# A change to a kernel

A Trainium2 kernel in raw Bass. Each change is traced through the code before it is run; then its result is given, and at the end why.

## The inputs

The reference program's inputs, by name, type and shape:

~~~text
x: float32 [50000, 128]
src: int32 [25000]
dst: int32 [25000]
edge_weight: float32 [25000]
L0_gnn_W: float32 [128, 128]
L0_gnn_b: float32 [128]
L0_gnn_prelu_a: float32 [128]
L1_gnn_W: float32 [128, 128]
L1_gnn_b: float32 [128]
L2_gnn_W: float32 [128, 128]
L2_gnn_att_src: float32 [4, 32]
L2_gnn_att_dst: float32 [4, 32]
L2_gnn_gat_bias: float32 [128]
L2_gnn_bn_gamma: float32 [128]
L2_gnn_bn_beta: float32 [128]
L3_gnn_W_e: float32 [256, 256]
L3_gnn_b_e: float32 [256]
L3_gnn_W_n1: float32 [384, 256]
L3_gnn_b_n1: float32 [256]
L3_gnn_W_n2: float32 [256, 128]
L3_gnn_b_n2: float32 [128]
~~~

## The kernel

This version passes the check below. Parts that the changes do not touch are left out, as marked.

~~~python
import concourse.bass as bass
from concourse import mybir
from contextlib import ExitStack
F32 = mybir.dt.float32
I32 = mybir.dt.int32
F16 = mybir.dt.float16
ALU = mybir.AluOpType
ACT = mybir.ActivationFunctionType
AX = mybir.AxisListType
N, D = 50000, 128
E = 25000
H, C = 4, 32
SW = 2 * H
GW = 128 + SW
MW = 128 + H
EH = 256
EPT = 125
RW = EPT + 1
NT = E // EPT
HT = NT // 2
GT = 4
NGE = NT // GT
MIDDLE = 12
SLOTS = NT * RW
ROWS = N + SLOTS
NF = N // 128
MAIN = 128 * NF
TAIL = N - MAIN
XD = 4
XFULL = NF // XD
XG = XFULL + 2
# ... lines 32 to 37 stand in the diff
EPS = 1e-5
BIG = float(1 << 20)
LOW = -1e30
MAGIC = 12582912.0
def known(g):
    return isinstance(g, int)
def before(g, n):
    return known(g) and g < n
def there(g, n):
    return not known(g) or 0 <= g < n
def steps(eng, groups, depth, ahead, body, unroll=4):
    head = unroll * (-(-(depth - 1 + unroll) // unroll))
    main = head + unroll * ((groups - 1 - ahead - head) // unroll)
    for t in range(head):
        body(t, t % unroll)
    with eng.Fori(head // unroll, main // unroll) as i:
        for u in range(unroll):
            body(i * unroll + u, u)
    for t in range(main, groups + depth):
        body(t, t % unroll)
def straight(groups, depth, body, unroll=4):
    for t in range(groups + depth):
        body(t, t % unroll)
def landed(g, s, ring, dmas=1):
    if known(g):
        return 16 * dmas * (g // ring + 1)
    return (g - s) * (16 * dmas // ring) + 16 * dmas
def gate(kp, eng, sem, value):
    eng.wait_ge(sem, value)
    eng.sem_inc(kp.s_gate, 1)
class Mem:
    def __init__(self, nc, ctx, tag, marks=None, side=None):
        self.nc, self.ctx, self.tag, self.side = nc, ctx, tag, side
        self.marks = ctx if marks is None else marks
        self.sems = []
    def sb(self, name, shape, dt=F32):
        return self.ctx.enter_context(self.nc.sbuf_tensor(f"{self.tag}_{name}", shape, dt, side=self.side))
    def ps(self, name, shape):
# ... lines 76 to 82 left out
def main_rows(table, width):
    return table[0:MAIN, 0:width].rearrange("(p r) d -> p r d", p=128)
def state_rows(table, at=N):
    return table[at:at + SLOTS, :].rearrange("(p k) d -> p k d", p=RW)
def slot_rows(table, g):
    return table.rearrange("(p k) d -> p k d", p=RW)[:, bass.ds(g * GT, GT), :]
def wide_view(table, g):
    if known(g) and g == XFULL:
        return main_rows(table, 128)[:, XFULL * XD:NF, :]
    if known(g) and g == XFULL + 1:
        return table[MAIN:N, 0:128].rearrange("(p r) d -> p r d", r=1)
    return main_rows(table, 128)[:, bass.ds(g * XD, XD), :]
def wide_size(g):
    if known(g) and g == XFULL:
        return 128, NF - XFULL * XD
    if known(g) and g == XFULL + 1:
        return TAIL, 1
    return 128, XD
def wide_column(g, q):
    if known(g) and g == XFULL + 1:
        return NF
    return g * XD + q
def pair_size(t):
    if known(t) and 2 * t == XFULL - 1:
        return 128, NF - 2 * t * XD
    if known(t) and 2 * t == XFULL + 1:
        return TAIL, 1
# ... lines 110 to 113 left out
class Keep:
    def __init__(self, m):
        sb = m.sb
# ... lines 117 to 132 left out
        self.mask = sb("mask", [128, NF + 1])
# ... lines 134 to 136 left out
        self.w0 = sb("w0", [128, 128])
        self.w1t = sb("w1t", [128, 128])
        self.wg = sb("wg", [128, GW])
        self.b0 = sb("b0", [128, 1])
        self.nb0 = sb("nb0", [128, 1])
        self.b01 = sb("b01", [128, 1])
        self.oma = sb("oma", [128, 1])
        self.noma = sb("noma", [128, 1])
        self.low0 = sb("low0", [128, 1])
        self.b1 = sb("b1", [128, GT, 128])
        self.dinv2 = sb("dinv2", [RW, NT])
        self.bn = sb("bn", [128, 4])
        self.s_gate = m.sem("gate")
        self.s_gathered = m.ring("rows_gathered", 4)
        self.s_scattered = m.ring("rows_scattered", 4)
        self.s_bound = m.sem("bound_gathered")
        self.s_first_idx = m.sem("first_idx")
        self.s_copied = m.sem("x_copied")
        self.s_joined = m.sem("rtable_joined")
        self.gam = sb("gam", [128, 3])
        self.s_ge, self.s_gd = m.ring("g_loaded", 4), m.ring("own_g_loaded", 4)
        self.s_x2, self.e_x2 = m.ring("x2_loaded", 8), m.ring("e_x2_loaded", 4)
        self.gathered = [0] * 4
        self.scattered = [0] * 4
    def wide(self, m):
        self.S0 = m.sb("S0", [RW, NGE, GT * 128])
    def select(self, g, q):
        o = slice(q * RW, (q + 1) * RW)
        if known(g):
            return self.S0[:, g, o]
        return self.S0[:, bass.ds(g, 1), o].rearrange("p a e -> p (a e)")
    def rows(self, g):
        if known(g):
            return self.S0[:, g, :].rearrange("p (q d) -> p q d", q=GT)
        return self.S0[:, bass.ds(g, 1), :].rearrange("p a (q d) -> p (a q) d", q=GT)
    def later(self, m):
        self.SA = m.sb("SA", [RW, NT, SW])
        self.mr2 = m.sb("mr2", [128, NF + 1, 2])
        self.smr = m.sb("smr", [RW, NT, 2])
    def ahead(self, m):
        self.Xs = [m.sb(f"xs{i}", [RW, GT, XR]) for i in range(4)]
        self.Xd = [m.sb(f"xd{i}", [RW, GT, 128]) for i in range(4)]
        self.irs = [m.sb(f"irs{i}", [RW, GT], I32) for i in range(4)]
        self.ird = [m.sb(f"ird{i}", [RW, GT], I32) for i in range(4)]
    def counts(self, gathers, scatters, ring=4):
        before = list(self.gathered), list(self.scattered)
        for s in range(ring):
            uses = len(range(s, NGE, ring))
            self.gathered[s] += 16 * gathers * uses
            self.scattered[s] += 16 * scatters * uses
        return before
def phase_prep(nc, m, kp, T, a):
    sb, sem = m.sb, m.sem
    s_mem, s_iota, s_id = sem("memset"), sem("iota"), sem("ident")
    s_ld, s_w, s_f = sem("loads"), sem("weights"), sem("dve")
    s_ix = m.ring("early_index", 6)
    s_pe, s_act, s_rows = sem("pe"), sem("act"), sem("rows_stored")
    s_gam = sem("norm_vectors")
    Ei = sb("Ei", [HT, 2, RW + 1], I32)
    Si = sb("Si", [HT, 2, RW], I32)
    Wf = sb("Wf", [HT, 2, RW])
    eidi = sb("eidi", [HT, 2, RW + 1], I32)
    sloti = sb("sloti", [HT, 2, RW + 1], I32)
    Df = sb("Df", [HT, 2, RW + 1])
    Sf = sb("Sf", [HT, 2, RW])
    eid = sb("eid", [HT, 2, RW + 1])
    slot = sb("slot", [HT, 2, RW + 1])
    fl = sb("fl", [HT, 2, EPT])
    llf = sb("llf", [HT, 2, RW])
    v = sb("v", [HT, 3, 2, EPT])
    sc = sb("sc", [HT, 3, 2, EPT])
    zs = sb("zs", [HT, EPT])
    zr = sb("zr", [1, NT])
    row = sb("row", [1, 3, NT])
    rex = sb("rex", [1, 3, NT + 1])
    cx = sb("cx", [HT, 3, 2])
    tl = sb("tl", [HT, 2, RW])
    dinv = sb("dinv", [HT, 2, RW])
    sidxf = sb("sidxf", [HT, 2, RW])
    rst, rb = kp.rst, kp.rb
# ... lines 217 to 237 left out
    def _(pool):
# ... lines 239 to 258 left out
        pool.iota(sloti[:, :, :], [[HT * RW, 2], [1, RW + 1]], base=N, channel_multiplier=RW).then_inc(s_iota, 1)
        for g in (1, 2, 3):
            for w, (dst, idx) in enumerate(((kp.Xs[g], kp.irs[g]), (kp.Xd[g], kp.ird[g]))):
                pool.wait_ge(s_ix[2 * (g - 1) + w], 16 * GT)
                gather_rows(pool, dst, a["x"], idx, kp.s_gathered[g])
    @block.sync
    def _(sp):
# ... lines 266 to 287 left out
        for b in range(2):
            sp.dma_start(half(T["dr"], b), drs[:, b, :]).then_inc(s_rows, 16)
        sp.wait_ge(s_f, 5)
        for b in range(2):
            sp.dma_start(half(T["fm"], b), f5[:, b, 1:RW]).then_inc(s_rows, 16)
            sp.dma_start(half(T["f5"], b), f5[:, b, :]).then_inc(s_rows, 16)
            sp.dma_start(half(T["bm"], b), bm[:, b, :]).then_inc(s_rows, 16)
        sp.wait_ge(s_rows, 128)
        sp.wait_ge(s_gam, 48)
    @block.vector
    def _(dve):
# ... lines 299 to 371 left out
        done(dve.tensor_reduce(kp.wg[:, MW:GW], wtmp[:, 1, :].rearrange("p (h c) -> p h c", h=H), AX.X, ALU.add))
        done(dve.tensor_scalar(btf[:, :], bsf[:, :], N + (RW - 1) / 2.0, 1.0 / RW, ALU.subtract, ALU.mult))
# ... lines 374 to 376 left out
        dve.tensor_scalar(kp.bslot[:, :], btf[:, :], float(N * NT - N), None, ALU.subtract)
        done(dve.tensor_scalar(kp.brow[:, :], btf[:, :], float(N * NT), None, ALU.subtract))
    @block.scalar
    def _(act):
        for g in (1, 2, 3):
            for w, (idx, edge) in enumerate(((kp.irs[g], "src"), (kp.ird[g], "dst"))):
# ... lines 383 to 385 left out
        for i in range(EARLY):
            act.dma_start(piece(T["XR"], i)[:, 0:D], piece(a["x"], i)).then_inc(kp.s_copied, 16)
# ... lines 388 to 412 left out
def piece(table, i):
    return table[i * (N // PIECES):(i + 1) * (N // PIECES), :]
def gather_rows(pool, dst, table, idx, s_rows, lo=0, hi=D):
    for q in range(GT):
        pool.indirect_dma_start(dst[:, q, lo:hi], None, table,
                                bass.IndirectOffsetOnAxis(ap=idx[:, q:q + 1], axis=0)).then_inc(s_rows, 16)
def phase_hist(nc, m, kp, T, a):
    sb, sem = m.sb, m.sem
    NC = NF + 1
    ip = sb("ip", [RW, 128], F16)
    ir = sb("ir", [RW, NC], F16)
    nid = sb("nid", [128, NC])
    tri = sb("tri", [128, 128])
    k0 = sb("k0", [RW, NT])
    r0 = sb("r0", [RW, NT])
    ta = sb("ta", [RW, NT])
    tb = sb("tb", [RW, NT])
    pk = sb("pk", [RW, NT])
    rk = sb("rk", [RW, NT])
    A = [sb(f"a{i}", [RW, GT, 128], F16) for i in range(2)]
    B = [sb(f"b{i}", [RW, GT, NC], F16) for i in range(2)]
    nrk = sb("nrk", [RW, NT])
    sq = [sb(f"sq{i}", [RW, NC]) for i in range(2)]
    cnt = sb("cnt", [128, NC])
    cum = sb("cum", [128, NC])
    zn = sb("zn", [128, NC])
    tot = sb("tot", [128, 2])
    pre = sb("pre", [128, 3])
    t1 = sb("t1", [128, NC])
    c1 = sb("c1", [128, NC])
    sd = sb("sd", [128, NC])
    RT = sb("RT", [128, NC, 2])
    psH = m.ps("count", [128, 512])
    psP = m.ps("prefix", [128, 512])
    s_set, s_d, s_one, s_pe, s_pre, s_sd, s_st = (sem("constants"), sem("dve"), sem("one_hot"), sem("counted"), sem("prefix"),
                                                  sem("root"), sem("rtable_stored"))
    s_sq, s_oneb = sem("squared"), sem("one_hot_by_scalar")
    block = m.ctx.enter_context(nc.Block(no_gpsimd_drain=True))
    @block.gpsimd
    def _(pool):
        pool.iota(ip[:, :], [[1, 128]], base=0, channel_multiplier=0, allow_small_or_imprecise_dtypes=True).then_inc(s_set, 1)
        pool.iota(ir[:, :], [[1, NC]], base=0, channel_multiplier=0, allow_small_or_imprecise_dtypes=True).then_inc(s_set, 1)
        pool.memset(zn[:, :], 0.0).then_inc(s_set, 1)
        pool.iota(nid[:, 0:NF], [[1, NF]], base=0, channel_multiplier=NF, allow_small_or_imprecise_dtypes=True).then_inc(s_set, 1)
        pool.iota(nid[:, NF:NC], [[1, 1]], base=MAIN, channel_multiplier=1, allow_small_or_imprecise_dtypes=True).then_inc(s_set, 1)
        pool.affine_select(out=tri[:, :], in_=kp.ones[:, :], compare_op=ALU.is_ge, fill=0.0,
                           base=-1, pattern=[[1, 128]], channel_multiplier=-1).then_inc(s_set, 1)
        pool.wait_ge(kp.s_first_idx, 4)
        pool.wait_ge(s_one, NGE)
        gather_rows(pool, kp.Xs[0], a["x"], kp.irs[0], kp.s_gathered[0])
        gather_rows(pool, kp.Xd[0], a["x"], kp.ird[0], kp.s_gathered[0])
    @block.sync
    def _(sp):
        for i in range(EARLY, EARLY + MIDDLE):
            sp.dma_start(piece(T["XR"], i)[:, 0:128], piece(a["x"], i)).then_inc(kp.s_copied, 16)
        sp.wait_ge(s_d, 20)
        sp.dma_start(T["R"][0:MAIN, :].rearrange("(p r) c -> p r c", p=128), RT[:, 0:NF, :]).then_inc(s_st, 16)
        sp.dma_start(T["R"][MAIN:N, :], RT[0:TAIL, NF, :]).then_inc(s_st, 16)
        sp.wait_ge(s_st, 32)
    @block.vector
    def _(dve):
        n = [0]
        def done(ins):
            n[0] += 1
            ins.then_inc(s_d, 1)
            dve.wait_ge(s_d, n[0])
        dve.tensor_copy(kp.irs[0][:, :], kp.srci[:, 0:GT])
        dve.tensor_copy(kp.ird[0][:, :], kp.dsti[:, 0:GT]).then_inc(kp.s_first_idx, 4)
        done(dve.tensor_scalar(ta[:, :], kp.dcol[:, :], (NF - 1) / 2.0, 1.0 / NF, ALU.subtract, ALU.mult))
        done(dve.tensor_scalar(tb[:, :], ta[:, :], MAGIC, None, ALU.add))
        done(dve.tensor_scalar(k0[:, :], tb[:, :], MAGIC, None, ALU.subtract))
        dve.tensor_scalar(ta[:, :], k0[:, :], 128.0, None, ALU.is_ge)
        done(dve.scalar_tensor_tensor(r0[:, :], k0[:, :], -float(NF), kp.dcol[:, :], ALU.mult, ALU.add))
        dve.scalar_tensor_tensor(tb[:, :], r0[:, :], 128.0, ta[:, :], ALU.subtract, ALU.mult)
        done(dve.scalar_tensor_tensor(rk[:, :], r0[:, :], float(NF), ta[:, :], ALU.subtract, ALU.mult))
        dve.tensor_tensor(pk[:, :], k0[:, :], tb[:, :], ALU.add)
        done(dve.tensor_tensor(rk[:, :], r0[:, :], rk[:, :], ALU.subtract))
        dve.tensor_scalar(nrk[:, :], rk[:, :], -1.0, None, ALU.mult)
        done(dve.memset(pk[0:1, :], -1.0))
        dve.wait_ge(s_set, 6)
        def body(t, u):
            if there(t, NGE):
                r = u % 2
                if not before(t, 2):
                    dve.wait_ge(s_pe, t - 1)
                for q in range(GT):
                    k = bass.ds(t * GT + q, 1)
                    ins = dve.tensor_scalar(A[r][:, q, :], ip[:, :], pk[:, k], None, ALU.is_equal)
                    if q < GT - 1:
                        dve.tensor_scalar(B[r][:, q, :], ir[:, :], rk[:, k], None, ALU.is_equal)
                ins.then_inc(s_one, 1)
        steps(dve, NGE, 1, 0, body)
        dve.wait_ge(s_pe, NGE)
        done(dve.tensor_copy(cnt[:, :], psH[:, 0:NC]))
        dve.tensor_copy(tot[:, 1:2], cnt[:, NF:NC])
        done(dve.tensor_reduce(tot[:, 0:1], cnt[:, 0:NF], AX.X, ALU.add))
        dve.tensor_scalar(kp.mask[:, :], cnt[:, :], 0.0, None, ALU.is_equal)
        done(dve.tensor_scalar(c1[:, :], cnt[:, :], 1.0, None, ALU.add))
        dve.wait_ge(s_pre, 1)
        done(dve.tensor_copy(pre[:, :], psP[:, 0:3]))
        dve.tensor_tensor_scan(cum[:, 0:NF], zn[:, 0:NF], cnt[:, 0:NF], pre[:, 0:1], ALU.add, ALU.add)
        done(dve.scalar_tensor_tensor(cum[:, NF:NC], pre[:, 1:2], pre[:, 2:3], cnt[:, NF:NC], ALU.add, ALU.add))
        done(dve.tensor_scalar(t1[:, :], cum[:, :], 63.0, 1.0 / EPT, ALU.subtract, ALU.mult))
        done(dve.tensor_scalar(t1[:, :], t1[:, :], MAGIC, None, ALU.add))
        done(dve.tensor_scalar(t1[:, :], t1[:, :], MAGIC, 1.0 - EPT * NT, ALU.subtract, ALU.mult))
        done(dve.scalar_tensor_tensor(t1[:, :], cum[:, :], float(NT), t1[:, :], ALU.mult, ALU.add))
        done(dve.scalar_tensor_tensor(t1[:, :], t1[:, :], float(N), nid[:, :], ALU.add, ALU.subtract))
        done(dve.scalar_tensor_tensor(cum[:, :], t1[:, :], 1.0, kp.mask[:, :], ALU.mult, ALU.mult))
        done(dve.tensor_tensor(t1[:, :], t1[:, :], cum[:, :], ALU.subtract))
        dve.wait_ge(s_sd, 1)
        dve.reciprocal(RT[:, :, 1], sd[:, :])
        done(dve.tensor_tensor(RT[:, :, 0], t1[:, :], nid[:, :], ALU.add))
    @block.scalar
    def _(act):
        act.wait_ge(s_d, 7)
        act.wait_ge(s_set, 6)
        def body(t, u):
            if there(t, NGE):
                r = u % 2
                if not before(t, 2):
                    act.wait_ge(s_pe, t - 1)
                k = bass.ds(t * GT + GT - 1, 1)
                act.activation(sq[r][:, :], ir[:, :], ACT.Square, bias=nrk[:, k]).then_inc(s_sq, 1)
                gate(kp, act, s_sq, t + 1)
                act.activation(B[r][:, GT - 1, :], sq[r][:, :], ACT.Relu, bias=kp.ones[0:RW, 0:1], scale=-1.0).then_inc(s_oneb, 1)
        steps(act, NGE, 1, 0, body)
        act.wait_ge(s_d, 10)
        act.activation(sd[:, :], c1[:, :], ACT.Sqrt).then_inc(s_sd, 1)
    @block.tensor
    def _(pe):
        def body(t, u):
            if there(t, NGE):
                r = u % 2
                pe.wait_ge(s_one, t + 1)
                pe.wait_ge(s_oneb, t + 1)
                for q in range(GT):
                    first, final = known(t) and t == 0 and q == 0, known(t) and t == NGE - 1 and q == GT - 1
                    ins = pe.matmul(psH[:, 0:NC], A[r][:, q, :], B[r][:, q, :], start=first, stop=final)
                ins.then_inc(s_pe, 1)
        steps(pe, NGE, 1, 0, body)
        pe.wait_ge(s_d, 9)
        pe.matmul(psP[:, 0:2], tri[:, :], tot[:, :], start=True, stop=True)
        pe.matmul(psP[:, 2:3], kp.ones[:, :], tot[:, 0:1], start=True, stop=True).then_inc(s_pre, 1)
def phase_first(nc, m, kp, T, a):
    sb, sem = m.sb, m.sem
    X = [sb(f"x{i}", [128, XD, 128]) for i in range(8)]
    Hh = [sb(f"h{i}", [128, XD, 128]) for i in range(4)]
    HTr = [sb(f"ht{i}", [128, XD, 128]) for i in range(2)]
    Rp = [sb(f"rp{i}", [128, XD, 128]) for i in range(2)]
    Qp = [sb(f"qp{i}", [128, XD, 128]) for i in range(2)]
    ST = 2 * XD + 2 * GT
    st = [sb(f"st{i}", [128, ST, 6]) for i in range(2)]
# ... lines 565 to 570 left out
    Xs, Xd, irs, ird = kp.Xs, kp.Xd, kp.irs, kp.ird
# ... lines 572 to 578 left out
    AT = sb("at", [128, GT, RW])
# ... lines 580 to 591 left out
    s_set, s_st, s_mv, s_sd, s_rs, s_nb, s_h = (sem("scales_set"), sem("stats"), sem("meanvar"), sem("std"), sem("rstd"),
# ... lines 593 to 596 left out
    e_idx, s_rows, e_dr = kp.s_first_idx, kp.s_gathered, m.ring("e_drow_loaded", 2)
# ... lines 598 to 613 left out
        p, n = wide_size(g)
        return b[:, 0:n * p].rearrange("f (n p) -> f n p", n=n)
    def rowps(b, g):
        p, n = wide_size(g)
        return b[0:p, 0:n * 128].rearrange("p (n d) -> p n d", n=n)
    def complete(t, u):
        if known(t):
            return 16 * GT * sum(gathers(i) for i in range(u, t + 1, 4))
        return landed(t, u, 4, 2 * GT) + 16 * GT * (NR // 4)
    @block.sync
    def _(sp):
        def load(t, u):
            for h in range(2):
                g, s = 2 * t + h, 2 * u + h
                if there(g, XG):
                    if not before(g, 8):
                        gate(kp, sp, s_s1[s], landed(t - 4, u, 4))
                    sp.dma_start(cut(X[s], g), wide_view(a["x"], g)).then_inc(s_x[s], 16)
            if there(t, NGE):
                r = u % 2
                if not before(t, 2):
                    gate(kp, sp, e_s0, t - 1)
                sp.dma_start(dr[r][:, :].rearrange("p (k j) -> p k j", k=GT),
                             T["dr"][bass.ds(t * GT, GT), :].partition_broadcast(RW)).then_inc(e_dr[r], 16)
        load(0, 0)
        def body(t, u):
            load(t + 1, (u + 1) % 4)
            g2, u2 = t - 2, (u - 2) % 4
            for h in range(2):
                g, s = 2 * g2 + h, 2 * u2 + h
                if there(g, XG):
                    gate(kp, sp, s_x1, g + 1)
                    sp.dma_start(wide_view(T["XX"], g), cut(X[s], g)).then_inc(s_s1[s], 16)
                if h == 0 and there(g2, NGE):
                    gate(kp, sp, e_x1, g2 + 1)
                    sp.dma_start(state_rows(T["XX"])[:, bass.ds(g2 * GT, GT), :], Xo[u2 % 2][:, :, :]).then_inc(e_s1[u2 % 2], 16)
            late = PIECES - EARLY - MIDDLE
            if before(t, late):
                i = EARLY + MIDDLE + t
                sp.dma_start(piece(T["XR"], i)[:, 0:D], piece(a["x"], i)).then_inc(kp.s_copied, 16)
            if before(t, 13):
                for i in range(2 * t, min(2 * t + 2, PIECES)):
                    sp.dma_start(piece(T["XR"], i)[:, D:XR], piece(T["R"], i)).then_inc(kp.s_joined, 16)
        straight(NGE, 10, body)
        for s in range(8):
            sp.wait_ge(s_s1[s], 16 * len(range(s, XG, 8)))
        for s in range(2):
            sp.wait_ge(e_s1[s], 16 * len(range(s, NGE, 2)))
    @block.gpsimd
    def _(pool):
        def body(t, u):
            if not there(t, NGE):
                return
            gate(kp, pool, e_idx, t + 1)
            if not before(t, 4):
                gate(kp, pool, e_dd, t - 3)
            if not before(t, 4):
                gate(kp, pool, e_m, (t - 3) * GT)
            if before(t, NR):
                gather_rows(pool, Xs[u], T["R"], irs[u], s_rows[u], D, XR)
# ... lines 674 to 680 stand in the diff
            if known(t) and t == NR - 1:
                gate(kp, pool, kp.s_copied, 16 * PIECES)
                gate(kp, pool, kp.s_joined, 16 * PIECES)
        steps(pool, NGE, 10, 0, body)
    @block.vector
    def _(dve):
        def indices(g, s):
            if there(g, NGE) and not before(g, 4):
                dve.wait_ge(s_rows[s], complete(g - 4, s) + gathered[s])
                dve.tensor_copy(irs[s][:, :], kp.srci[:, bass.ds(g * GT, GT)])
                dve.tensor_copy(ird[s][:, :], kp.dsti[:, bass.ds(g * GT, GT)]).then_inc(e_idx, 1)
        for i in range(2):
            dve.memset(st[i][:, :, :], 1.0).then_inc(s_set, 1)
        dve.wait_ge(s_set, 2)
        def stats(t, u):
            r = u % 2
            for h in range(2):
                g = 2 * t + h
                if there(g, XG):
                    p, n = wide_size(g)
                    dve.wait_ge(s_x[2 * u + h], landed(t, u, 4))
                    for q in range(n):
                        dve.bn_stats(st[r][0:p, XD * h + q, :], X[2 * u + h][0:p, q, :])
            dve.wait_ge(s_rows[u], complete(t, u) + gathered[u])
            for w, x in enumerate((Xs[u], Xd[u])):
                for q in range(GT):
                    ins = dve.bn_stats(st[r][0:RW, 2 * XD + w * GT + q, :], x[:, q, 0:D])
            ins.then_inc(s_st, 1)
            cols = bass.ds(t * GT, GT)
            dve.tensor_copy(kp.idx[:, cols], Xs[u][:, :, D])
            dve.tensor_tensor(dd[r][:, :], Xs[u][:, :, D + 1], kp.dinvc[:, cols], ALU.mult).then_inc(e_dd, 1)
        def aggregate(t, u):
            r = u % 2
            gate(kp, dve, s_st, t + 1)
            dve.tensor_tensor(df[:, :], st[r][:, :, 1], st[r][:, :, 4], ALU.subtract).then_inc(s_df, 1)
            if not before(t, 2):
                dve.wait_ge(s_nb, t - 1)
                dve.wait_ge(e_bi, t - 1)
            dve.tensor_tensor(mv[r][:, :, 0], st[r][:, :, 1], st[r][:, :, 4], ALU.add)
            dve.tensor_tensor(mv[r][:, :, 1], st[r][:, :, 2], st[r][:, :, 5], ALU.add).then_inc(s_m2, 1)
            dve.wait_ge(s_df, t + 1)
            dve.scalar_tensor_tensor(dq[:, :], df[:, :], 32.0, df[:, :], ALU.mult, ALU.mult).then_inc(s_dq, 1)
# ... lines 723 to 725 left out
        def scale(t, u):
            r = u % 2
            p, n = pair_size(t)
            cols = bass.ds(t * GT, GT)
# ... lines 730 to 735 left out
            dve.tensor_tensor(sc[r][:, GT:2 * GT], rs[r][0:RW, 2 * XD + GT:ST], kp.dinv2[:, cols], ALU.mult).then_inc(e_sc, 1)
# ... lines 737 to 792 left out
    def _(act):
# ... lines 794 to 831 left out
        def edge_rows(g, s, q):
# ... lines 833 to 839 left out
            for w, (dst, x) in enumerate(((M[r], Xs[s]), (Hd[r], Xd[s]))):
                c = w * GT + q
                act.activation(dst[:, q, :], x[:, q, 0:D], ACT.Relu, bias=bi[r][:, c:c + 1],
                               scale=sc[r][:, c:c + 1]).then_inc((e_m, e_hd)[w], 1)
        def body(t, u):
# ... lines 845 to 861 left out
            if there(t, NGE):
                r = u % 2
                act.wait_ge(s_mv, t + 1)
                act.activation(sd[r][:, :], mv[r][:, :, 1], ACT.Sqrt, bias=kp.eps[:, 0:1], scale=1.0 / D).then_inc(s_sd, 1)
# ... lines 866 to 952 left out
def phase_second(nc, m, kp, T, a, so):
    sb, sem = m.sb, m.sem
    Xs = [sb(f"xs{i}", [RW, GT, 128]) for i in range(4)]
    Xp = [sb(f"xp{i}", [RW, GT, 128]) for i in range(4)]
    irs = [sb(f"irs{i}", [RW, GT], I32) for i in range(4)]
# ... lines 958 to 967 left out
    G = [sb(f"g{i}", [RW, GT, GW]) for i in range(4)]
# ... lines 969 to 972 left out
    s_idx, s_rows, s_xp = sem("idx_ready"), kp.s_gathered, m.ring("state_loaded", 4)
# ... lines 974 to 986 left out
    def _(sp):
        def load(g, s):
            if there(g, NGE):
# ... lines 990 to 992 left out
                sp.dma_start(Xp[s][:, :, :], state_rows(T["XX"])[:, bass.ds(g * GT, GT), :]).then_inc(s_xp[s], 16)
# ... lines 994 to 999 left out
        def body(t, u):
            g, s = t - 8, u
            if there(g, NGE):
                gate(kp, sp, s_ge, g + 1)
                sp.dma_start(slot_rows(T["G"], g), G[s][:, :, :]).then_inc(s_sg[s], 16)
# ... lines 1005 to 1007 left out
            if there(g, NGE):
                gate(kp, sp, s_x2, g + 1)
                sp.dma_start(state_rows(T["XX"], ROWS)[:, bass.ds(g * GT, GT), :], Xp[s][:, :, :]).then_inc(s_s2[s], 16)
# ... lines 1011 to 1015 left out
    def _(pool):
        def body(t, u):
            if there(t, NGE):
# ... lines 1019 to 1021 left out
                gather_rows(pool, Xs[u], T["XX"][0:ROWS, :], irs[u], s_rows[u])
# ... lines 1023 to 1026 left out
        for g in range(4):
            gather_rows(pool, so.Xs[g], T["XX"], kp.idx2[:, g * GT:(g + 1) * GT], s_rows[g])
    @block.vector
    def _(dve):
        def indices(g, s):
            if there(g, NGE):
                if not before(g, 4):
                    dve.wait_ge(s_rows[s], landed(g - 4, s, 4, GT) + gathered[s])
                dve.tensor_copy(irs[s][:, :], kp.idx[:, bass.ds(g * GT, GT)]).then_inc(s_idx, 1)
        for g in range(3):
            indices(g, g)
        dve.tensor_scalar(kp.idx2[:, :], kp.idx[:, :], float(N), float(SLOTS), ALU.is_ge, ALU.mult).then_inc(s_far, 1)
        dve.wait_ge(s_far, 1)
        dve.tensor_tensor(kp.idx2[:, :], kp.idx2[:, :], kp.idx[:, :], ALU.add).then_inc(s_far, 1)
        def body(t, u):
# ... lines 1042 to 1044 left out
            if there(t, NGE):
                dve.wait_ge(s_rows[u], landed(t, u, 4, GT) + gathered[u])
                dve.tensor_tensor(Xs[u][:, :, :], Xs[u][:, :, :], kp.b1[0:RW, :, :], ALU.subtract).then_inc(s_x1, 1)
# ... lines 1048 to 1052 left out
            if there(t, NGE):
                dve.wait_ge(s_x1, t + 1)
                for q in range(GT):
                    ins = dve.bn_stats(st[r][:, q, :], Xs[u][:, q, :])
# ... lines 1057 to 1080 left out
            if there(g8, NGE):
                dve.wait_ge(s_ge, g8 + 1)
                dve.tensor_copy(kp.SA[:, bass.ds(g8 * GT, GT), :], G[s8][:, :, 128:GW]).then_inc(s_sa, 1)
# ... lines 1084 to 1101 left out
    def _(act):
# ... lines 1103 to 1107 left out
        def body(t, u):
# ... lines 1109 to 1114 left out
            if there(g8, NGE):
# ... lines 1116 to 1119 left out
                act.activation(G[s8][:, :, :].rearrange("p (b q) w -> p b (q w)", b=2),
                               psG[0:RW, :].rearrange("p (b w) -> p b w", b=2)[:, :, 0:2 * GW], ACT.Copy).then_inc(s_ge, 1)
# ... lines 1122 to 1131 left out
            for q in range(GT):
# ... lines 1133 to 1137 left out
                if there(g1, NGE):
                    if q == 0 and not before(g1, 4):
                        act.wait_ge(s_a, g1 - 3)
                    row(rb, 0, M[s1], Xs[s1], q)
        steps(act, NGE, 9, 3, body)
    @block.tensor
    def _(pe):
# ... lines 1145 to 1153 left out
        def body(t, u):
# ... lines 1155 to 1174 left out
            if there(g7, NGE):
# ... lines 1176 to 1178 left out
                for q in range(GT):
                    o = 512 * (q // 2) + GW * (q % 2)
                    ins = pe.matmul(psG[0:RW, o:o + GW], HT2[r7][:, q, :], kp.wg[:, :], start=True, stop=True)
                ins.then_inc(s_g, 1)
        straight(NGE, 8, body)
class Sources:
    def __init__(self, m):
        self.Xs = [m.sb(f"xs{i}", [RW, GT, 128]) for i in range(4)]
# ... lines 1187 to 1194 left out
def load_g(kp, sp, T, lo, g, s):
    sp.dma_start(lo.Ge[s][:, :, :], slot_rows(T["GE"], g)).then_inc(kp.s_ge[s], 16)
    sp.dma_start(lo.Gd[s][:, :, :], slot_rows(T["G"], g)[:, :, 0:128]).then_inc(kp.s_gd[s], 16)
# ... lines 1198 to 1203 left out
def phase_project(nc, m, kp, T, a, sx, so):
    sb, sem = m.sb, m.sem
# ... lines 1206 to 1214 left out
    Xs = so.Xs
    irs = [sb(f"irs{i}", [RW, GT], I32) for i in range(4)]
# ... lines 1217 to 1220 left out
    Bd = sb("bd", [HT, 2, GW])
# ... lines 1222 to 1229 left out
    s_set, s_st, s_mv, s_sd, s_rc, s_rm, s_nb, s_h, s_n = (sem("scales_set"), sem("stats"), sem("meanvar"), sem("std"),
        sem("rstd"), sem("masked"), sem("bias"), sem("h"), sem("gram"))
    s_bd, s_b8, s_b8s, s_sa, s_sam = kp.s_bound, sem("bound_packed"), sem("bound_stored"), sem("bound_loaded"), sem("own_scores")
    e_idx, s_rows = sem("e_idx"), kp.s_gathered
# ... lines 1234 to 1243 left out
    def _(sp):
        def load(t, u):
            for h in range(2):
                g, s = 2 * t + h, 2 * u + h
                if there(g, XG):
                    if not before(g, 8):
                        gate(kp, sp, s_h, g - 7)
                    sp.dma_start(cut(X[s], g), wide_view(T["XX"], g)).then_inc(s_x[s], 16)
        load(0, 0)
        load(1, 1)
        def body(t, u):
            load(t + 2, (u + 2) % 4)
            if known(t) and t == 0:
# ... lines 1257 to 1259 left out
            if known(t) and t == 1:
# ... lines 1261 to 1270 left out
    def _(pool):
        for b in range(2):
            pool.indirect_dma_start(Bd[:, b, :], None, T["G"],
# ... lines 1274 to 1276 left out
        def body(t, u):
            if there(t, NGE) and not before(t, 4):
                gate(kp, pool, e_idx, t - 3)
                gate(kp, pool, e_h, t - 3)
                gather_rows(pool, Xs[u], T["XX"], irs[u], s_rows[u])
        steps(pool, NGE, 1, 0, body)
    @block.vector
    def _(dve):
        def indices(g, s):
            if there(g, NGE) and not before(g, 4):
                dve.wait_ge(s_rows[s], landed(g - 4, s, 4, GT) + gathered[s])
                dve.tensor_copy(irs[s][:, :], kp.idx2[:, bass.ds(g * GT, GT)]).then_inc(e_idx, 1)
        dve.tensor_copy(wc[:, :], kp.wg[:, 0:128])
        for i in range(4):
            dve.memset(mv[i][:, :, :], 1.0).then_inc(s_set, 1)
        dve.wait_ge(s_set, 4)
        def body(t, u):
            r, k = u % 2, u
            indices(t + 3, (u + 3) % 4)
            if there(t, NGE):
# ... lines 1297 to 1303 left out
                dve.wait_ge(s_rows[u], landed(t, u, 4, GT) + gathered[u])
                for q in range(GT):
                    ins = dve.bn_stats(st[r][0:RW, 2 * XD + q, :], Xs[u][:, q, :])
# ... lines 1307 to 1341 left out
            if known(t) and t == 3:
# ... lines 1343 to 1348 left out
            if known(t) and t == 0:
                dve.wait_ge(s_bd, 32)
                dve.tensor_copy(B8[:, :, :], Bd[:, :, 128:GW]).then_inc(s_b8, 1)
# ... lines 1352 to 1360 left out
    def _(act):
        act.wait_ge(s_one, 4)
        def body(t, u):
# ... lines 1364 to 1368 left out
            if there(g, NGE):
# ... lines 1370 to 1372 left out
                for q in range(GT):
                    ins = act.activation(He[rg][:, q, :], Xs[k][:, q, :], ACT.Relu, bias=bie[k][:, q:q + 1],
# ... lines 1375 to 1398 left out
    def _(pe):
        def gram(g, w):
# ... lines 1401 to 1404 left out
            for q in range(n):
                first, final = known(g) and g == 0 and q == 0, known(g) and g == XG - 1 and q == n - 1
# ... lines 1407 to 1446 left out
def phase_softmax(nc, m, kp, T, a, sx, lo):
    sb, sem = m.sb, m.sem
# ... lines 1449 to 1467 left out
    s_d, s_pe, s_z, s_e = sem("dve"), sem("pe"), sem("set"), sem("exp")
# ... lines 1469 to 1481 left out
    def _(pe):
# ... lines 1483 to 1491 left out
        pe.wait_ge(s_d, 4)
# ... lines 1493 to 1495 left out
        pe.wait_ge(s_d, 6)
# ... lines 1497 to 1499 left out
        pe.wait_ge(s_d, 10)
# ... lines 1501 to 1503 left out
        pe.wait_ge(s_d, 13)
# ... lines 1505 to 1507 left out
        pe.wait_ge(s_d, 15)
# ... lines 1509 to 1513 left out
    def _(dve):
        n = [0]
        def done(ins):
            n[0] += 1
            ins.then_inc(s_d, 1)
            dve.wait_ge(s_d, n[0])
# ... lines 1520 to 1560 left out
        for b in range(2):
            ks = slice(b * HT, (b + 1) * HT)
# ... lines 1563 to 1572 left out
    def _(act):
        act.wait_ge(s_d, 21)
        act.activation(sx.P[:, :, :], ev[:, 0, :, :], ACT.Exp).then_inc(s_e, 1)
        act.activation(sx.PS[:, :, :], ev[:, 1, :, :], ACT.Exp).then_inc(s_e, 1)
def phase_attend(nc, m, kp, T, a, sx, lo, ro):
    sb, sem = m.sb, m.sem
# ... lines 1579 to 1585 left out
    row = sb("row", [1, 256])
# ... lines 1587 to 1601 left out
    def _(sp):
# ... lines 1603 to 1611 left out
        for t in range(2):
            for g in (2 * t, 2 * t + 1):
                sp.dma_start(ro.X2[g][:, :, :], wide_view(T["XX"], g)).then_inc(kp.s_x2[g], 16)
            sp.dma_start(ro.Xe[t][:, :, :], state_rows(T["XX"], ROWS)[:, t * GT:(t + 1) * GT, :]).then_inc(kp.e_x2[t], 16)
# ... lines 1616 to 1618 left out
    def _(dve):
        def weigh(g, s):
            if there(g, NGE):
                cols = bass.ds(g * GT, GT)
# ... lines 1623 to 1626 left out
                for dst, src, p, done in ((M[s], Ge[s], sx.P, s_m), (U[s], Gd[s], sx.PS, s_u)):
                    dve.tensor_tensor(dst[:, :, 0:128].rearrange("p q (h c) -> p q h c", h=H),
                                      src[:, :, :].rearrange("p q (h c) -> p q h c", h=H),
                                      p[:, cols, :].unsqueeze(3).to_broadcast([RW, GT, H, C]), ALU.mult)
                    dve.tensor_copy(dst[:, :, 128:MW], p[:, cols, :]).then_inc(done, 1)
# ... lines 1632 to 1727 left out
def phase_x3(nc, m, kp, T, a, out, ro):
    sb, sem = m.sb, m.sem
# ... lines 1730 to 1740 left out
    RT = [sb(f"rt{i}", [128, XD, 128]) for i in range(4)]
    X3 = [sb(f"x3{i}", [128, XD, 128]) for i in range(4)]
# ... lines 1743 to 1745 left out
    nbm = sb("nbm", [128, NF + 1])
# ... lines 1747 to 1773 left out
    def erows(tab, g, at=N):
        return state_rows(T[tab], at)[:, bass.ds(g * GT, GT), :]
    @block.sync
    def _(sp):
        def load(t, u):
            for h in range(2):
                g = 2 * t + h
                if there(g, XG):
                    if not before(g, 8):
                        gate(kp, sp, s_x3, g - 7)
                    sp.dma_start(cut(X2[2 * u + h], g), wide_view(T["XX"], g)).then_inc(s_x[2 * u + h], 16)
            if there(t, NGE):
                if not before(t, 4):
                    gate(kp, sp, e_x3, t - 3)
                sp.dma_start(Xe[u][:, :, :], erows("XX", t, ROWS)).then_inc(e_x[u], 16)
        def body(t, u):
            if known(t) and t == 1:
# ... lines 1791 to 1793 left out
            for h in range(2):
                g = 2 * g1 + h
                if there(g, XG):
                    gate(kp, sp, s_x3, g + 1)
                    sp.dma_start(wide_view(T["X3"], g), cut(X3[(2 * s + h) % 4], g)).then_inc(s_s3[(2 * s + h) % 4], 16)
            ge, se = t - 2, (u - 2) % 4
            if there(ge, NGE):
                gate(kp, sp, e_x3, ge + 1)
                sp.dma_start(erows("X3", ge), kp.rows(ge)).then_inc(e_s3[se], 16)
# ... lines 1803 to 1815 left out
    def _(dve):
# ... lines 1817 to 1823 left out
        dve.scalar_tensor_tensor(nbm[:, 0:NF], kp.mr2[:, 0:NF, 0], -1.0, kp.mr2[:, 0:NF, 1], ALU.mult, ALU.mult).then_inc(s_nb, 1)
        dve.scalar_tensor_tensor(nbm[0:TAIL, NF:NF + 1], kp.mr2[0:TAIL, NF:NF + 1, 0], -1.0, kp.mr2[0:TAIL, NF:NF + 1, 1],
                                 ALU.mult, ALU.mult).then_inc(s_nb, 1)
        done(dve.tensor_tensor(v(10, 2), kp.bn[:, 0:2], kp.bn[:, 2:4], ALU.add))
        done(dve.tensor_scalar(v(0, 2), v(10, 2), 1.0 / N, None, ALU.mult))
# ... lines 1829 to 1845 left out
        def total(g, s):
# ... lines 1847 to 1850 left out
            dve.tensor_tensor(cut(X3[w], g), cut(X2[s], g), rowps(psB[s % 2], g), ALU.add).then_inc(s_x3, 1)
        def output(g, s, t, u):
# ... lines 1853 to 1859 left out
            dve.tensor_tensor(cut(OU[w], g), cut(X3[w], g), r2[0:p, 0:n, :], ALU.add).then_inc(s_out, 1)
# ... lines 1861 to 1866 left out
        def body(t, u):
# ... lines 1868 to 1879 left out
            if known(t) and t == 2:
# ... lines 1881 to 1894 left out
    def _(act):
# ... lines 1896 to 1913 left out
        def biased(g, s):
            if there(g, XG):
# ... lines 1916 to 1918 left out
                act.activation(feat(RT[s % 4], g), featps(psO[s % 2], g), ACT.Relu, bias=vec[:, 9:10]).then_inc(s_r, 1)
# ... lines 1920 to 1938 left out
    def _(pe):
# ... lines 1940 to 1958 left out
        def back(g, s):
            if there(g, XG):
# ... lines 1961 to 1964 left out
                for q in range(n):
                    ins = pe.transpose(psB[s % 2][0:p, q * 128:(q + 1) * 128], RT[s % 4][:, q, 0:p], kp.ident[:, :])
# ... lines 1967 to 1974 left out
def phase_mlp(nc, m, kp, T, a, out):
    sb, sem = m.sb, m.sem
    Xs = [sb(f"xs{i}", [RW, GT, 128]) for i in range(4)]
    Xd = [sb(f"xd{i}", [RW, GT, 128]) for i in range(8)]
    irs = [sb(f"irs{i}", [RW, GT], I32) for i in range(4)]
# ... lines 1980 to 1987 left out
    rt = [sb(f"rt{i}", [RW, GT]) for i in range(2)]
# ... lines 1989 to 1998 left out
    be = sb("be", [128, 2])
# ... lines 2000 to 2006 left out
    s_w, s_idx, s_rows, s_xd = sem("weights"), sem("idx_ready"), kp.s_gathered, m.ring("state_loaded", 8)
# ... lines 2008 to 2018 left out
    def _(sp):
        def own(t, u):
            if there(t, NGE):
                if not before(t, 8):
                    sp.wait_ge(s_o, t - 7)
                sp.dma_start(Xd[u][0:RW - 1, :, :], state_rows(T["X3"])[0:RW - 1, bass.ds(t * GT, GT), :]).then_inc(s_xd[u], 16)
# ... lines 2025 to 2061 left out
    def _(pool):
        for b in range(2):
            pool.indirect_dma_start(Bx[:, b, :], None, T["X3"],
# ... lines 2065 to 2067 left out
        def body(t, u):
            if there(t, NGE):
# ... lines 2070 to 2072 left out
                for q in range(GT):
                    pool.indirect_dma_start(Xs[u][:, q, :], None, T["X3"],
                                            bass.IndirectOffsetOnAxis(ap=irs[u][:, q:q + 1], axis=0)).then_inc(s_rows[u], 16)
            g, s = t - 7, (u - 7) % 4
            if there(g, NGE):
                gate(kp, pool, s_o, g + 1)
                gate(kp, pool, s_io, g + 1)
                for q in range(GT):
                    pool.indirect_dma_start(out, bass.IndirectOffsetOnAxis(ap=iro[s][:, q:q + 1], axis=0), OU[s][:, q, :], None,
                                            bounds_check=N - 1, oob_is_err=False).then_inc(s_sc[s], 16)
# ... lines 2083 to 2086 left out
    def _(dve):
        def indices(g, s):
            if there(g, NGE):
                if not before(g, 4):
                    dve.wait_ge(s_rows[s], landed(g - 4, s, 4, GT) + gathered[s])
                dve.tensor_copy(irs[s][:, :], kp.idx[:, bass.ds(g * GT, GT)]).then_inc(s_idx, 1)
        def stats(t, v):
# ... lines 2094 to 2096 left out
            dve.wait_ge(s_rows[u], landed(t, u, 4, GT) + gathered[u])
            dve.wait_ge(s_xd[v], landed(t, v, 8, 2))
            for w, x in enumerate((Xs[u], Xd[v])):
# ... lines 2100 to 2126 left out
        def scale(t, v):
            if there(t, NGE):
# ... lines 2129 to 2133 left out
                dve.tensor_tensor(rt[r][:, :], rs[r][:, GT:2 * GT], kp.tlastc[:, bass.ds(t * GT, GT)], ALU.mult).then_inc(s_rt, 1)
# ... lines 2135 to 2140 left out
        def body(t, v):
            r, u = v % 2, v % 4
            summed(t - 3, (v - 3) % 8)
            if there(t, NGE):
# ... lines 2145 to 2147 left out
                for q in range(GT):
                    ins = dve.tensor_scalar(Z[r][:, GT + q, :], Xd[v][:, q, :], mv[r][:, GT + q, 0:1], rt[r][:, q:q + 1], ALU.subtract, ALU.mult)
# ... lines 2150 to 2167 left out
    def _(act):
# ... lines 2169 to 2188 left out
        def rows(t, u):
            if there(t, NGE):
# ... lines 2191 to 2194 left out
                for q in range(GT):
                    ins = act.activation(Z[r][:, q, :], Xs[u][:, q, :], ACT.Relu, bias=nb[r][:, q:q + 1], scale=rs[r][:, q:q + 1])
# ... lines 2197 to 2235 left out
            if h == 0:
                pe.wait_ge(s_er, 2 * g + 2)
            for w in range(3):
                x = Hb[u][:, 1, :] if w == 0 else Eb[r][:, w - 1, :]
                ins = pe.matmul(psM[h][:, 0:W4], wn1[:, w, h * 128:(h + 1) * 128], x, start=(w == 0), stop=(w == 2))
            ins.then_inc(s_m, 1)
        def body(t, u):
            r = u % 2
            g1, u1 = t - 1, (u - 1) % 4
            g2, u2 = t - 2, (u - 2) % 4
            g3, r3 = t - 3, (u - 3) % 2
            attr(g1, u1, 0)
            attr(g1, u1, 1)
            if there(t, NGE):
                pe.wait_ge(s_z, t + 1)
                pe.wait_ge(s_zs, t + 1)
                if not before(t, 1):
                    pe.wait_ge(s_h, t)
                    pe.wait_ge(s_sp, t)
                for q in range(GT):
                    pe.transpose(psH[0][:, q * RW:(q + 1) * RW], Z[r][:, q, :], kp.ident[0:RW, 0:RW])
                    ins = pe.transpose(psH[1][:, q * RW:(q + 1) * RW], Z[r][:, GT + q, :], kp.ident[0:RW, 0:RW])
                ins.then_inc(s_t, 1)
            message(g2, u2, 0)
            message(g2, u2, 1)
            if there(g3, NGE):
                pe.wait_ge(s_ms, 2 * g3 + 2)
                if not before(g3, 2):
                    pe.wait_ge(s_v, g3 - 1)
                for q in range(GT):
                    for w in range(2):
                        ins = pe.matmul(psY[r3][0:RW, q * 128:(q + 1) * 128], Ms[r3][:, w, q * EPT:q * EPT + RW], wn2[:, w, :],
                                        start=(w == 0), stop=(w == 1))
                ins.then_inc(s_y, 1)
        straight(NGE, 4, body)
INPUTS = ["x", "src", "dst", "edge_weight", "L0_gnn_W", "L0_gnn_b", "L0_gnn_prelu_a", "L1_gnn_W", "L1_gnn_b",
          "L2_gnn_W", "L2_gnn_att_src", "L2_gnn_att_dst", "L2_gnn_gat_bias", "L2_gnn_bn_gamma", "L2_gnn_bn_beta",
# ... lines 2273 to 2279 stand in the diff
        kp = Keep(mk)
        marks = []
        with ExitStack() as most:
            kp.wide(Mem(nc, most, "k"))
            with ExitStack() as early:
                kp.ahead(Mem(nc, early, "a"))
                run(nc, marks, phase_prep, kp, T, a)
                run(nc, marks, phase_hist, kp, T, a)
                run(nc, marks, phase_first, kp, T, a)
            with ExitStack() as middle:
                kp.later(Mem(nc, middle, "l"))
                with ExitStack() as some:
                    with ExitStack() as gathers:
                        so = Sources(Mem(nc, gathers, "o", side="right"))
                        run(nc, marks, phase_second, kp, T, a, so)
                        sx = Scores(Mem(nc, some, "s"))
                        run(nc, marks, phase_project, kp, T, a, sx, so)
                    ro = Rows(Mem(nc, middle, "r", side="right"))
                    with ExitStack() as loads:
                        lo = Loads(Mem(nc, loads, "g"))
                        run(nc, marks, phase_softmax, kp, T, a, sx, lo)
                        run(nc, marks, phase_attend, kp, T, a, sx, lo, ro)
                run(nc, marks, phase_x3, kp, T, a, out, ro)
        run(nc, marks, phase_mlp, kp, T, a, out)
        marks.pop().close()
def runs_of(sems):
    numbers = sorted(s.num for s in sems)
    found = []
    for n in numbers:
        if found and found[-1].stop == n:
            found[-1] = range(found[-1].start, n + 1)
        else:
            found.append(range(n, n + 1))
    return found
def run(nc, marks, phase, *args):
    own = ExitStack()
# ... lines 2316 to 2325 left out
def kernel(**inputs):
# ... lines 2327 to 2335 left out
    out = nc.dram_tensor("out_0_dram", (N, D), F32, kind="ExternalOutput").ap()
    gnn_kernel(nc, a, out)
    return _run(nc, [arrays], core_ids=[0]).results[0]["out_0_dram"]
~~~

## The check

Each version is built for the chip and then run in the instruction-level simulator with its race detector on. The run must end, and the outputs must be finite and agree with the reference within bounds. A version can fail by a data race, a semaphore race, a deadlock, NaN or inf, wrong values, a read of memory that it has not written, or a refusal by the build. The simulator fills memory that was never written with NaN and refuses most reads of bytes that still belong to an earlier tile.

## Change 1, to the kernel above

~~~diff
--- before.py
+++ after.py
@@ -32,6 +32,7 @@
 W4 = GT * RW
 E4 = GT * EPT
 XR = D + 2
+XW = 192
 PIECES = 25
 EARLY = 2
 NR = 16
@@ -674,7 +675,7 @@
                 if t >= 4:
                     gather_rows(pool, Xs[u], a["x"], irs[u], s_rows[u])
             else:
-                gather_rows(pool, Xs[u], T["XR"], irs[u], s_rows[u], 0, XR)
+                gather_rows(pool, Xs[u], T["XR"][:, 0:XR], irs[u], s_rows[u], 0, XR)
             if not before(t, 4):
                 gate(kp, pool, e_x1, t - 3)
                 gather_rows(pool, Xd[u], a["x"], ird[u], s_rows[u])
@@ -2273,7 +2274,7 @@
           "L3_gnn_W_e", "L3_gnn_b_e", "L3_gnn_W_n1", "L3_gnn_b_n1", "L3_gnn_W_n2", "L3_gnn_b_n2"]
 def gnn_kernel(nc, a, out):
     T = {name: nc.dram_tensor(f"t_{name}", shape, F32, kind="Internal").ap() for name, shape in (
-        ("R", (N, 2)), ("XR", (N, XR)), ("XX", (ROWS + SLOTS, D)), ("G", (SLOTS, GW)), ("X3", (ROWS, D)),
+        ("R", (N, 2)), ("XR", (N, XW)), ("XX", (ROWS + SLOTS, D)), ("G", (SLOTS, GW)), ("X3", (ROWS, D)),
         ("GE", (SLOTS, D)), ("dr", (NT, RW)), ("fm", (NT, EPT)), ("f5", (NT, RW)), ("bm", (NT, RW)), ("XB", (NT, D)), ("B8", (NT, SW)))}
     with ExitStack() as whole:
         mk = Mem(nc, whole, "k")
~~~

### Trace

1. Hunk 1 adds the constant `XW = 192`. Hunk 2 changes the source of the joined gather in `phase_first` from `T["XR"]` to `T["XR"][:, 0:XR]`; it touches `Xs[u]`, `irs[u]` and `s_rows[u]`. Hunk 3 widens the DRAM table `XR` from (50000, 130) to (50000, 192). No SBUF tile, PSUM bank or semaphore is added.

2. Who uses the table? Its writers are `piece(T["XR"], i)[:, 0:D]` on the scalar queue for i = 0..1, `piece(T["XR"], i)[:, 0:128]` on sync in `phase_hist` for i = 2..13, and in `phase_first` the late copies for i = 14..24, since `late` = 25-2-12 = 11. The `R` columns go through `piece(T["XR"], i)[:, D:XR]`. The only printed reader is the changed gather.

3. Do the writers still match their sources in shape? `piece` slices 2000 rows. `[:, 0:D]` is [2000, 128] against x's [2000, 128], and `[:, D:XR]` is [2000, 2] against `R`'s [2000, 2]. Every writer names its columns, so 192 never reaches a shape. The row step grows from 520 to 768 bytes. Both old and new destinations are runs of 512 or 8 bytes per row.

4. Are the bytes of the gather written first? Columns 0..129 of every row are needed. The `s_joined` loop runs for t < 13 over `range(2 * t, min(2 * t + 2, PIECES))`: t=0 gives 0,1; t=6 gives 12,13; t=12 gives only 24. That makes 25 pieces. `s_copied` receives 2+12+11 = 25 increments of 16. Pool gates both at 400 = `16 * PIECES` when t == NR-1 = 15. Each total is reached only when all DMAs of its kind have landed, so rows 0..49999 are complete. Columns 130..191 stay unwritten.

5. Which trips take the new line? `steps(pool, NGE, 10, 0, body)` has NGE = 200/4 = 50. Its head is 4*ceil(13/4) = 16 and its main is 16+4*(33//4) = 48. Trips 0..15 are known and take the `before(t, NR)` branch through `R` and `x`. The loop covers 16..47, where `before` is False, and 48..49 are known but not below 16. All 34 of those trips use the sliced table, after the gates in trip 15. No early trip touches `XR`.

6. Does the destination fit? `dst[:, q, 0:130]` of `Xs[u]`, shape [126, 4, 130], is one row of 130 elements per partition. Sliced source rows hold 130. Without the slice the source would be 192 against 130; the slice keeps both sides equal. The Pool queue is SWDGE, the required path for an indirect DMA, and the dtype is fp32 on both sides.

7. Does an index i select byte 768*i or 520*i? The slice starts at element 0, so its base offset stays zero; its access pattern is [192, 50000], [1, 130]. An access pattern carries [step, count] per dimension, so axis 0 moves 192 elements. If the builder instead multiplied the index by the sliced width 130, i = 1 would start in column 130 of row 0, which is unwritten padding. No printed line computes the multiplier, and the Trainium skill does not say how it is formed. The other printed gathers take full-width sources (`T["XX"][0:ROWS, :]` cuts rows only), so they do not decide it. The printed access pattern has the right step; this remains the open risk.

8. Are the completion counts altered? `gather_rows` issues GT = 4 DMAs, each adding 16. `complete` for a loop trip gives `landed(t, u, 4, 8) + 16 * 4 * 4`. For t=16, u=0 that is 16*8/4*16+128+256 = 896. From the structure, trip 0 has only `R` and `Xd` or earlier-x counts that depend on the omitted `gathers`, but the new line issues the same number as the old one, so the sums do not move.

9. Is slot reuse affected? Before trip t, `e_dd` at t-3 and `e_m` at (t-3)*4 cover the previous readers of `Xs[u]`; `e_idx` covers `irs[u]`. For t=16 these are 13 and 52. The gather still writes columns 0..129 of the same slot.

10. Size and reach: 50000*192*4 = 38,400,000 bytes of DRAM, small against 24 GiB. The last access starts at 49999*768 and takes 520 bytes, inside the tensor. No unwritten column is named by the slice.

11. Forecast: a pass. The riskiest new access is the indirect read of a table whose row step exceeds its row width. It closes on the slice `[:, 0:XR]` with zero offset and step 192, provided that step scales the index. If it did not, the first failure would be a read of unwritten padding.

Verdict before the run: it passes the check (chance of passing: 66 in 100).

### Result

The version was refused by the build.

~~~text
AssertionError: indirect_dma_start: the indexed AP [[192, 50000], [1, 130]] (in_ when in_offset is given, out when out_offset is given) must be contiguous. The chip reads each indexed row at base + index * (product of the sizes after the offset axis) and ignores the AP's strides. Index a contiguous view instead, for example flatten the tensor and multiply the indices by the real row stride.
  line 685, in _: steps(pool, NGE, 10, 0, body)
  line 56, in steps: body(i * unroll + u, u)
  line 678, in body: gather_rows(pool, Xs[u], T["XR"][:, 0:XR], irs[u], s_rows[u], 0, XR)
  line 418, in gather_rows: pool.indirect_dma_start(dst[:, q, lo:hi], None, table,
~~~

## Trying a fix

Step 7 named this risk: the index of `T["XR"][:, 0:XR]` would be multiplied by 130, while rows lie 192 apart, as `[[192, 50000], [1, 130]]` shows. Hunk 2's slice is the fault. The full table is contiguous and gives multiplier 192; the 130-column destination should bound each row's read.

~~~diff
--- before.py
+++ after.py
@@ -676,5 +676,5 @@
                     gather_rows(pool, Xs[u], a["x"], irs[u], s_rows[u])
             else:
-                gather_rows(pool, Xs[u], T["XR"][:, 0:XR], irs[u], s_rows[u], 0, XR)
+                gather_rows(pool, Xs[u], T["XR"], irs[u], s_rows[u], 0, XR)
             if not before(t, 4):
                 gate(kp, pool, e_x1, t - 3)
~~~

The whole table has the pattern [192, 50000], [1, 192], so it is contiguous and the index moves 192 elements. The advice to flatten the tensor implies that the row length comes from the destination, here 130. The risk is a demand for equal widths, or a read of the unwritten columns 130 to 191. Counts, slots and space stay as they were, so a pass is more likely than not. Chance of passing: 73 in 100.

The patched version passed the check.

The run confirms that a 192-wide contiguous table builds with a 130-column destination and gives right values in the simulator; it was not run on a chip. The patch cures the fault: the index now moves 192 elements. It gives up only the column slice of hunk 2 and keeps the padded rows. No other printed indexed gather slices columns. That the destination alone bounds each row's read is inferred, not shown in the code.

## Why change 1 failed

The deciding rule comes from the message: an indexed pattern must be contiguous, since the row address is base plus index times the product of the sizes after the offset axis, and strides are ignored. Before the change `T["XR"]` was indexed whole at its declared width, `("XR", (N, XR))`, so that product and the row step agreed.

On a chip. The build refuses this version, so no program exists and nothing reaches a chip.

The trace in hindsight. Step 7 went wrong. It asked the right question and computed the right bad address, "column 130 of row 0", but then let the pattern's step count as evidence: "The printed access pattern has the right step". Step 11 turned this condition into a pass with "provided that step scales the index". Its fallback, that the first failure would be a read of unwritten padding, was also false: the build refuses the pattern before anything is read.

The printed code gave a warning. Every other printed gather source (`a["x"]`, `T["R"]`, `T["XX"][0:ROWS, :]`, `T["XX"]`, `T["G"]`, `T["X3"]`) is contiguous, so the new line was the only one to rely on the stride, and the passing kernel supported nothing about it.

Step 6 compared the widths 130 and 130 and treated the slice as what made the operand fit. The patched version passes with a 192-wide source and a 130-wide destination, so the slice was not needed. Step 10's start at 49999*768 rests on the same assumption as step 7; for the sliced pattern the message's formula gives 49999*520, and 49999*768 holds only once the whole table is indexed.

The trip counts of step 5, the 25 joined pieces of step 4 and the value 896 of step 8 recount correctly.

To carry over. Whenever the indexed side of an `indirect_dma_start` is a slice or another view of a table, check that its access pattern is contiguous; the builder refuses it otherwise. For a column slice, compare the row step with the product of the sizes after the offset axis: they must be equal. A column slice in a plain `dma_start` of the same table is no evidence for the indexed one.
